# TensorE program of the AdaLN/FFN kernel: finer waits on the transposed V halves in the opening G product, and a different split of the second-sweep G chunk around the LoRA logits and the x-tile transpose

A Trainium2 kernel in raw Bass, reviewed for correctness before it was run.

## The reference

~~~python
import numpy as np
import jax
import jax.numpy as jnp
def _softmax(x, axis=-1):
    return jax.nn.softmax(x, axis=axis)
def _gelu(x):
    return jax.nn.gelu(x, approximate=True)
def _silu(x):
    return jax.nn.silu(x)
def _sigmoid(x):
    return jax.nn.sigmoid(x)
def _layernorm(x, axis=-1, eps=1e-05):
    m = jnp.mean(x, axis=axis, keepdims=True)
    v = jnp.var(x, axis=axis, keepdims=True)
    return (x - m) / jnp.sqrt(v + eps)
def _scatter_add(tgt, idx, src, axis=0):
    return tgt.at[idx].add(src)
def _segment_sum(src, seg, n):
    return jax.ops.segment_sum(src, seg, n)
kernel_name = 'mk_adaln_ffn_d1_seqx_r4_1817b6'
def setup_inputs(seed: int=0):
    np.random.seed(seed)
    _w = jnp.asarray
    def _rec_inputs():
        import jax
        import jax.numpy as jnp
        _rk = jax.random.key(seed)
        x = -0.000125 + 0.9999 * jax.random.normal(jax.random.fold_in(_rk, 1), (8, 256, 1024), jnp.float32)
        _lenS = 256 - jax.random.randint(jax.random.fold_in(_rk, 7), (8,), 0, max(1, 256 // 4) + 1, jnp.int32)
        _lenS2 = 256 - jax.random.randint(jax.random.fold_in(_rk, 8), (8,), 0, max(1, 256 // 4) + 1, jnp.int32)
        itok_B_0_7 = jax.random.randint(jax.random.fold_in(_rk, 11), (8,), 0, 8, jnp.int32)
        return (x, itok_B_0_7)
    x, itok_B_0_7 = _rec_inputs()
    def _L0_cond_setup():
        import jax, jax.numpy as jnp
        import numpy as np
        TOP_K = 2
        LANG_BIAS = 5.0
        SCALING = 32.0 / 16.0
        LANGUAGE_PAD_ID = -1
        key = jax.random.key(seed)
        ks = jax.random.split(key, 6)
        B, T, D, O, E, R = (4, 512, 1024, 1024, 8, 16)
        x = jax.random.normal(ks[0], (B, T, D), dtype=jnp.float32)
        language_ids = jax.random.randint(ks[1], (B,), 0, E).astype(jnp.int64)
        W = jax.random.normal(ks[2], (O, D), dtype=jnp.float32) * (1.0 / np.sqrt(D))
        Wr = jax.random.normal(ks[3], (E, D), dtype=jnp.float32) * (1.0 / np.sqrt(D))
        A = jax.random.normal(ks[4], (E, R, D), dtype=jnp.float32) * (1.0 / np.sqrt(D))
        Bm = jax.random.normal(ks[5], (O, R), dtype=jnp.float32) * 0.0
        Bm = jnp.broadcast_to(Bm, (E, O, R)) + jax.random.normal(ks[5], (E, O, R), dtype=jnp.float32) * 0.02
        return {'x': x, 'language_ids': language_ids, 'W': W, 'Wr': Wr, 'A': A, 'B': Bm}
    _L0_cond_all = _L0_cond_setup()
    _L0_cond_in = {k: v for k, v in _L0_cond_all.items() if k in ('W', 'Wr', 'A', 'B')}
    del _L0_cond_all
    def _L0_ffn_setup():
        import jax, jax.numpy as jnp
        import numpy as np
        IN_F = 1024
        OUT_F = 1024
        N_CLUSTERS = 64
        THRESHOLD = 0.01
        TEMPERATURE = 0.1
        BATCH, SEQ = (4, 512)
        key = jax.random.key(seed)
        k1, k2, k3, k4, k5 = jax.random.split(key, 5)
        s = 1.0 / np.sqrt(IN_F)
        return {'input': jax.random.normal(k1, (BATCH, SEQ, IN_F), dtype=jnp.float32), 'weight': jax.random.normal(k2, (OUT_F, IN_F), dtype=jnp.float32) * s, 'bias': jax.random.uniform(k3, (OUT_F,), dtype=jnp.float32, minval=-s, maxval=s), 'centroids': jax.random.normal(k4, (N_CLUSTERS, IN_F), dtype=jnp.float32) * s, 'assignments': jax.random.randint(k5, (OUT_F,), 0, N_CLUSTERS, dtype=jnp.int32)}
    _L0_ffn_all = _L0_ffn_setup()
    _L0_ffn_in = {k: v for k, v in _L0_ffn_all.items() if k in ('weight', 'bias', 'centroids', 'assignments')}
    del _L0_ffn_all
    return {'x': x, 'itok_B_0_7': itok_B_0_7, 'L0_cond_W': _L0_cond_in['W'], 'L0_cond_Wr': _L0_cond_in['Wr'], 'L0_cond_A': _L0_cond_in['A'], 'L0_cond_B': _L0_cond_in['B'], 'L0_ffn_weight': _L0_ffn_in['weight'], 'L0_ffn_bias': _L0_ffn_in['bias'], 'L0_ffn_centroids': _L0_ffn_in['centroids'], 'L0_ffn_assignments': _L0_ffn_in['assignments']}
def reference(x, itok_B_0_7, L0_cond_W, L0_cond_Wr, L0_cond_A, L0_cond_B, L0_ffn_weight, L0_ffn_bias, L0_ffn_centroids, L0_ffn_assignments):
    import jax
    import jax.numpy as jnp
    def _L0_cond_ref(x, language_ids, W, Wr, A, B):
        import jax, jax.numpy as jnp
        import numpy as np
        TOP_K = 2
        LANG_BIAS = 5.0
        SCALING = 32.0 / 16.0
        LANGUAGE_PAD_ID = -1
        base = jnp.einsum('btd,od->bto', x, W)
        E = Wr.shape[0]
        logits = jnp.einsum('btd,ed->bte', x.astype(jnp.float32), Wr.astype(jnp.float32))
        expert_targets = language_ids
        valid = expert_targets >= 0
        tgt = jnp.where(valid, expert_targets, 0)
        bias = jax.nn.one_hot(tgt, E, dtype=logits.dtype) * LANG_BIAS
        bias = jnp.where(valid[:, None], bias, 0.0)
        logits = logits + bias[:, None, :]
        topw, topi = jax.lax.top_k(logits, TOP_K)
        weights = jax.nn.softmax(topw, axis=-1)
        gates = jnp.sum(jax.nn.one_hot(topi, E, dtype=weights.dtype) * weights[..., None], axis=-2)
        gates = gates.astype(x.dtype)
        h = jnp.einsum('btd,erd->bter', x, A)
        lora_out = jnp.einsum('bter,bte,eor->bto', h, gates, B)
        return base + SCALING * lora_out
    def _L0_ffn_ref(input, weight, bias, centroids, assignments):
        import jax, jax.numpy as jnp
        import numpy as np
        IN_F = 1024
        OUT_F = 1024
        N_CLUSTERS = 64
        THRESHOLD = 0.01
        TEMPERATURE = 0.1
        BATCH, SEQ = (4, 512)
        shape = input.shape
        x = input.reshape(-1, shape[-1])
        dots = jax.nn.softmax(x @ centroids.T / TEMPERATURE, axis=-1)
        hits = dots > THRESHOLD
        query_sel = jnp.any(hits, axis=1)
        cluster_sel = jnp.any(hits, axis=0)
        row_sel = cluster_sel[assignments]
        dense = x @ weight.T + bias
        out = jnp.where(query_sel[:, None] & row_sel[None, :], dense, jnp.zeros((), dense.dtype))
        return out.reshape(*shape[:-1], -1)
    x = x + _L0_ffn_ref(_L0_cond_ref(x, itok_B_0_7, L0_cond_W, L0_cond_Wr, L0_cond_A, L0_cond_B), L0_ffn_weight, L0_ffn_bias, L0_ffn_centroids, L0_ffn_assignments)
    return x
_drawn_inputs = setup_inputs
def setup_inputs(seed=0):
    import zlib
    import numpy as np
    out = dict(_drawn_inputs(seed))
    spreads = {}
    factors = {'L0_cond_Wr': 4.992, 'L0_ffn_bias': 4.394}
    for name, (base, spread) in spreads.items():
        noise = np.random.default_rng([zlib.crc32(name.encode()), seed]).standard_normal(out[name].shape)
        drawn = base * np.exp(spread * noise) if base else spread * noise
        out[name] = jnp.asarray(drawn.astype(out[name].dtype))
    for name, factor in factors.items():
        out[name] = (out[name] * factor).astype(out[name].dtype)
    return out
~~~

## The kernel before

This version passed the check below.

Parts that the change does not touch are left out, as marked.

~~~python
from contextlib import ExitStack
import concourse.bass as bass
from concourse import mybir
ALU = mybir.AluOpType
ACT = mybir.ActivationFunctionType
AX_X = mybir.AxisListType.X
F32 = mybir.dt.float32
F32R = mybir.dt.float32r
BF16 = mybir.dt.bfloat16
I32 = mybir.dt.int32
U32 = mybir.dt.uint32
P = 128
HALF = 512
LANG_BIAS = 5.0
SCALING = 2.0
THRESHOLD = 0.01
TEMPERATURE = 0.1
def adaln_ffn_kernel(nc, x, ids, W, Wr, A, B, V, bias, cent, assign, out):
    NB, S, D = x.shape
    O = W.shape[0]
    E, R, _ = A.shape
    C = cent.shape[0]
    FO = V.shape[0]
    ER = E * R
    T = NB * S
    NT = T // P
    NPAIR = NT // 2
    KD = D // P
    KO = O // P
    KG = KD + 1
    AW = ER + E
    AWG = AW + C
    LO_A, LO_WR = AWG + C, AWG + C + ER
    F1 = HALF - C
    F2 = FO - F1
    CH = F2 // 2
    V1_TURNS, V2_TURNS = 4, KD - 2
    V1_ROWS, V2_ROWS = F1 // V1_TURNS, F2 // V2_TURNS
    TURN_V2 = V1_TURNS
    TURN_A = TURN_V2 + V2_TURNS
    TURN_PAIR = TURN_A + 1
    G_BASE = [(KG + 1) // 2, KG // 2]
    BANK = [1, 0]
    assert S == 2 * P and ER == P and KD == KO == NPAIR == 8 and FO == 2 * HALF and C < P and E <= 8
    x_t = x.rearrange("b s d -> (b s) d")
    out_t = out.rearrange("b s d -> (b s) d")
    W_t = W.rearrange("(p j) d -> p j d", j=KO)
    B_t = B.rearrange("e (p j) r -> p e (j r)", j=KO)
    xt_dram = nc.dram_tensor("xt_scratch", [NT * P, D], F32, kind="Internal").ap()
    def b_view(raw):
# ... lines 51 to 55 left out
    with ExitStack() as ctx:
        def sb(name, shape, dt, stack=ctx):
            return stack.enter_context(nc.sbuf_tensor(name, shape, dt))
        def sem(name):
            return ctx.enter_context(nc.semaphore(name))
# ... lines 61 to 103 left out
        g_lo = sb("g_lo", [P, KG, FO], F32R)
        vt2_hi = sb("vt2_hi", [P, KO, F2], F32R)
        vt2_lo = sb("vt2_lo", [P, KO, F2], F32R)
        wraw = [sb(f"wraw{b}", [P, KO, P], F32) for b in range(2)]
        w_hi = [sb(f"w{b}_hi", [P, KO, P], F32R) for b in range(2)]
        w_lo = [sb(f"w{b}_lo", [P, KO, P], F32R) for b in range(2)]
        with ExitStack() as first_sweep:
            vt1_hi = sb("vt1_hi", [P, KO, HALF], F32R, first_sweep)
            vt1_lo = sb("vt1_lo", [P, KO, HALF], F32R, first_sweep)
        xt_hi[1] = sb("xt1_hi", [P, KD, P], F32R)
        xt_lo[1] = sb("xt1_lo", [P, KD, P], F32R)
# ... lines 115 to 124 left out
        ps_turn = ctx.enter_context(nc.psum_tensor("ps_turn", [P, 2, HALF], F32))
        ps_aw = ctx.enter_context(nc.psum_tensor("ps_aw", [P, 2, HALF], F32))
        ps_out = ctx.enter_context(nc.psum_tensor("ps_out", [P, 2, FO], F32))
        ps_g = [ps_out[:, 0, c * HALF:(c + 1) * HALF] for c in range(2)]
        ps_hgt = ps_out[:, 1, 0:2 * P]
        ps_turn_v = [ps_turn, ps_out[:, 1, :].rearrange("p (h f) -> p h f", h=2)]
        LAST_PARTS = [slice(0, HALF), slice(HALF, HALF + HALF // 2), slice(HALF + HALF // 2, FO)]
        ps_last = [ps_out[:, 0, LAST_PARTS[0]], ps_out[:, 0, LAST_PARTS[1]], ps_turn[:, 0, 0:HALF // 2]]
        cent_landed = sem("cent_landed")
        small_landed = sem("small_landed")
# ... lines 135 to 146 left out
        turn_hi = [sem(f"turn_hi{h}") for h in range(2)]
        turn_lo = [sem(f"turn_lo{h}") for h in range(2)]
        w_hi_done = [sem(f"w_hi_done{b}") for b in range(2)]
        w_lo_done = [sem(f"w_lo_done{b}") for b in range(2)]
        g_ready = [sem(f"g_ready{c}") for c in range(2)]
        g_hi_done = [sem(f"g_hi_done{c}") for c in range(2)]
        g_lo_done = [sem(f"g_lo_done{c}") for c in range(2)]
# ... lines 154 to 183 left out
        ROUTER_STEPS = 14
        WARM_UP = 17
        SOFT_STEPS = 8
        block = ctx.enter_context(nc.Block())
        @block.sync
        def _(sp):
# ... lines 190 to 199 left out
            load_w(0, 0, None)
            for v in range(V1_TURNS):
                sp.dma_start(vraw[v][0:V1_ROWS, :], V[v * V1_ROWS:(v + 1) * V1_ROWS, :]).then_inc(v_landed[v], 16)
                if v == 1:
# ... lines 204 to 219 left out
            load_x(1, 1)
            def second_sweep(n, buf, visit, last=False):
                load_w(buf, visit, n)
                for c in range(2):
                    sp.wait_ge(turned[1], TURN_PAIR + 2 * n + c + 1)
                    load_x(c, c if last else 2 * n + 2 + c)
                    sp.wait_ge(xt_kept[c], 2 * n + 2)
                    sp.dma_start(xt_dram[bass.ts(2 * n + c, P), :],
                                 xt_raw[c][:].rearrange("p k t -> p (k t)")).then_inc(xt_stored[c], 16)
            second_sweep(0, 0, 5)
            with sp.Fori(0, NPAIR // 2 - 1) as i:
                second_sweep(2 * i + 1, 1, i + 5)
                second_sweep(2 * i + 2, 0, i + 6)
            second_sweep(NPAIR - 1, 1, 8, last=True)
            sp.wait_ge(g_ready[0], G_BASE[0])
            sp.wait_ge(g_ready[1], G_BASE[1])
            sp.dma_start(bias_row[:], bias.partition_broadcast(P)).then_inc(bias_landed, 16)
            def load_xt(b, tile):
# ... lines 238 to 280 left out
        def _(act):
# ... lines 282 to 300 left out
            split_w(0, 0, is_b=True)
            for v in range(V1_TURNS):
                turn_to(lambda h: vt1_hi[:, 4 * h:4 * h + 4, v * V1_ROWS:(v + 1) * V1_ROWS], v, V1_ROWS,
                        ps_turn_v[v % 2])
                if v == 1:
                    act.wait_ge(small_turned, 1)
                    copy(vt1_hi[:, :, F1:HALF],
                         ps_aw[:, 1, :].rearrange("p (k c) -> p k c", c=C)).then_inc(small_hi, 1)
            def g_block(m, bank, visit):
                act.wait_ge(g_ready[bank], visit + 1)
                copy(g_hi[:, bass.ds(m, 1), 0:F1].rearrange("p a f -> p (a f)"), ps_g[bank][:, 0:F1])
                dst = gb[:, 0:C] if isinstance(m, int) and m == 0 else \
                    aw[:, bass.ds(m - 1, 1), AW:AWG].rearrange("p a c -> p (a c)")
                copy(dst, ps_g[bank][:, F1:HALF]).then_inc(g_hi_done[bank], 1)
            split_w(1, 0)
            g_block(0, 0, 0)
            with act.Fori(0, V2_TURNS // 2) as i:
                for s in range(2):
                    act.wait_ge(g_ready[s], i + 1)
                    split_w(s, i + 1)
                    turn_to(lambda h: vt2_hi[:, 4 * h:4 * h + 4, bass.ts(2 * i + s, V2_ROWS)],
                            TURN_V2 + 2 * i + s, V2_ROWS)
                    g_block(2 * i + s + 1, 1 - s, i + s)
            act.wait_ge(g_ready[0], KD // 2)
            split_w(0, KD // 2)
            turn_to(lambda h: aw[:, 4 * h:4 * h + 4, 0:ER], TURN_A)
            act.wait_ge(small_turned, 2)
            copy(aw[:, :, ER:AW], ps_aw[:, 0, 0:KD * E].rearrange("p (k e) -> p k e", e=E)).then_inc(small_hi, 1)
            g_block(KD - 1, 1, KD // 2 - 1)
            act.wait_ge(g_ready[1], KD // 2)
            split_w(1, KD // 2, is_b=True)
            g_block(KD, 0, KD // 2)
            def g_chunk(c, m):
                bank = BANK[c]
                act.wait_ge(g_ready[bank], G_BASE[bank] + m + 1)
                copy(g_hi[:, bass.ds(m, 1), F1 + c * CH:F1 + (c + 1) * CH].rearrange("p a f -> p (a f)"),
                     ps_g[bank][:, 0:CH]).then_inc(g_hi_done[bank], 1)
# ... lines 338 to 354 left out
            def second_sweep(n, buf, visit):
# ... lines 356 to 371 left out
                if first:
                    act.wait_ge(g_ready[0], G_BASE[0])
                else:
                    act.wait_ge(g_ready[BANK[1]], G_BASE[BANK[1]] + n)
                split_w(buf, visit)
                for c in range(2):
                    g_chunk(c, n)
                    take_rest(c, n)
            second_sweep(0, 0, 5)
# ... lines 381 to 394 left out
            softmax_exp(NPAIR - 1)
            g_chunk(0, KD)
            act.wait_ge(aw_ready[1], NPAIR)
            g_chunk(1, KD)
            split_tile(1, 0, 1)
            act.wait_ge(hgt_stored, NPAIR)
# ... lines 401 to 407 left out
        def _(dve):
            def rest(dst, src, hi):
                return nc.vector.tensor_tensor(dst, src, hi.bitcast(F32), ALU.subtract)
            def turn_to(hi_of_half, lo_of_half, number, width=P, ps=ps_turn):
                for h in range(2):
                    dve.wait_ge(turn_hi[h], number + 1)
                    rest(lo_of_half(h), ps[:, h, 0:4 * width].rearrange("p (k t) -> p k t", t=width),
                         hi_of_half(h)).then_inc(turn_lo[h], 1)
            def split_w(buf, visit, is_b=False):
                dve.wait_ge(w_hi_done[buf], visit + 1)
# ... lines 418 to 426 left out
            split_w(0, 0, is_b=True)
            for v in range(V1_TURNS):
                turn_to(lambda h: vt1_hi[:, 4 * h:4 * h + 4, v * V1_ROWS:(v + 1) * V1_ROWS],
                        lambda h: vt1_lo[:, 4 * h:4 * h + 4, v * V1_ROWS:(v + 1) * V1_ROWS], v, V1_ROWS,
                        ps_turn_v[v % 2])
                if v == 1:
                    dve.wait_ge(small_hi, 1)
                    rest(vt1_lo[:, :, F1:HALF], ps_aw[:, 1, :].rearrange("p (k c) -> p k c", c=C),
                         vt1_hi[:, :, F1:HALF]).then_inc(small_lo, 1)
            def g_block(m, bank, visit):
                dve.wait_ge(g_hi_done[bank], visit + 1)
                at = (slice(None), bass.ds(m, 1), slice(0, F1))
                rest(g_lo[at].rearrange("p a f -> p (a f)"), ps_g[bank][:, 0:F1],
                     g_hi[at].rearrange("p a f -> p (a f)"))
                if isinstance(m, int) and m == 0:
                    lo, hi = gb[:, C:2 * C], gb[:, 0:C]
                else:
                    lo, hi = (aw[:, bass.ds(m - 1, 1), at:at + C].rearrange("p a c -> p (a c)") for at in (AWG, AW))
                rest(lo, ps_g[bank][:, F1:HALF], hi).then_inc(g_lo_done[bank], 1)
            split_w(1, 0)
            g_block(0, 0, 0)
            with dve.Fori(0, V2_TURNS // 2) as i:
                for s in range(2):
                    split_w(s, i + 1)
                    turn_to(lambda h: vt2_hi[:, 4 * h:4 * h + 4, bass.ts(2 * i + s, V2_ROWS)],
                            lambda h: vt2_lo[:, 4 * h:4 * h + 4, bass.ts(2 * i + s, V2_ROWS)],
                            TURN_V2 + 2 * i + s, V2_ROWS)
                    g_block(2 * i + s + 1, 1 - s, i + s)
            split_w(0, KD // 2)
# ... lines 456 to 466 left out
                                    ALU.is_equal).then_inc(setup_step, 1)
            nc.vector.tensor_scalar(as_neg[:], as_raw[:], 0.0, float(C), ALU.is_lt, ALU.mult).then_inc(setup_step, 1)
            dve.wait_ge(setup_step, 3)
            nc.vector.tensor_scalar(lang_bias[:], lang_bias[:], LANG_BIAS, None, ALU.mult).then_inc(setup_step, 1)
            nc.vector.tensor_tensor(as_neg[:], as_raw[:], as_neg[:], ALU.add).then_inc(setup_step, 1)
            dve.wait_ge(setup_step, 5)
            nc.vector.tensor_scalar(as_neg[:], as_neg[:], 0.0, float(C - 1), ALU.max, ALU.min).then_inc(setup_step, 1)
            dve.wait_ge(setup_step, 6)
            nc.vector.tensor_scalar(onehot_a[:], as_neg[:], pidx[0:C, :], None, ALU.is_equal).then_inc(setup_step, 1)
            dve.wait_ge(setup_step, 7)
            g_block(KD, 0, KD // 2)
            def g_chunk(c, m):
                bank = BANK[c]
                dve.wait_ge(g_hi_done[bank], G_BASE[bank] + m + 1)
                at = (slice(None), bass.ds(m, 1), slice(F1 + c * CH, F1 + (c + 1) * CH))
                rest(g_lo[at].rearrange("p a f -> p (a f)"), ps_g[bank][:, 0:CH],
                     g_hi[at].rearrange("p a f -> p (a f)")).then_inc(g_lo_done[bank], 1)
            def route(n):
                base = ROUTER_STEPS * n
                def add_rest(c):
                    nc.vector.tensor_tensor(hg[:, c, :], ps_aw[:, c, 0:ER], aw_rest[:, c, 0:ER],
                                            ALU.add).then_inc(router, 1)
                dve.wait_ge(rest_taken, 2 * n + 2)
                nc.vector.tensor_tensor(rl[:], ps_aw[:, :, ER:AW], aw_rest[:, :, ER:AW], ALU.add).then_inc(router, 1)
                dve.wait_ge(router, base + 1)
                nc.vector.tensor_tensor(rl[:], rl[:], lang_bias[:, bass.ds(n, 1), :].broadcast_to([P, 2, E]),
                                        ALU.add).then_inc(router, 1)
                dve.wait_ge(router, base + 2)
                add_rest(0)
                for c in range(2):
                    nc.vector.max(m8[:, c, :], rl[:, c, :]).then_inc(router, 1)
                dve.wait_ge(router, base + 5)
                nc.vector.tensor_tensor(diff[:].unsqueeze(2), m8[:, :, 1:2], m8[:, :, 0:1],
                                        ALU.subtract).then_inc(router, 1)
                for c in range(2):
                    nc.vector.max_index(idx8[:, c, :], m8[:, c, :], rl[:, c, :]).then_inc(router, 1)
                add_rest(1)
                dve.wait_ge(router, base + 8)
                nc.vector.tensor_tensor(pick[:], iota8[:].unsqueeze(1).unsqueeze(1).broadcast_to([P, 2, 2, E]),
                                        idx8[:, :, 0:2].unsqueeze(3).broadcast_to([P, 2, 2, E]),
                                        ALU.is_equal).then_inc(router, 1)
                dve.wait_ge(e2_ready, n + 1)
                nc.vector.tensor_scalar(den[:], e2[:], 1.0, 1.0 / SCALING, ALU.add, ALU.mult).then_inc(router, 1)
                dve.wait_ge(router, base + 11)
                nc.vector.reciprocal(wts[:, :, 0], den[:]).then_inc(router, 1)
                dve.wait_ge(router, base + 12)
                nc.vector.tensor_tensor(wts[:, :, 1], wts[:, :, 0], e2[:], ALU.mult).then_inc(router, 1)
                dve.wait_ge(router, base + 13)
                nc.vector.tensor_tensor(pick[:], pick[:], wts[:].unsqueeze(3).broadcast_to([P, 2, 2, E]),
                                        ALU.mult).then_inc(router, 1)
                dve.wait_ge(router, base + 14)
                nc.vector.tensor_tensor(gates[:], pick[:, :, 0, :], pick[:, :, 1, :],
                                        ALU.add).then_inc(gates_ready, 1)
                dve.wait_ge(gates_ready, n + 1)
                nc.vector.tensor_tensor(hg[:].rearrange("p c (e r) -> p c e r", r=R),
                                        hg[:].rearrange("p c (e r) -> p c e r", r=R),
                                        gates[:].unsqueeze(3).broadcast_to([P, 2, E, R]),
                                        ALU.mult).then_inc(hg_ready, 1)
            def split_hgt(n):
                dve.wait_ge(hgt_hi_done, n + 1)
                rest(hgt_lo[:], ps_hgt, hgt_hi[:]).then_inc(hgt_lo_done, 1)
                nc.vector.tensor_copy(hgt_all[:, bass.ts(n, 2 * P)], ps_hgt).then_inc(hgt_stored, 1)
            def softmax_max(n):
                dve.wait_ge(logits_rest, n + 1)
                nc.vector.tensor_tensor(logits[:], ps_aw[:, :, AW:AWG], aw_rest[:, :, 0:C], ALU.add).then_inc(soft, 1)
                dve.wait_ge(soft, SOFT_STEPS * n + 1)
                nc.vector.tensor_reduce(mx[:], logits[:], AX_X, ALU.max).then_inc(soft, 1)
                dve.wait_ge(soft, SOFT_STEPS * n + 2)
                nc.vector.tensor_scalar(negb[:], mx[:], -1.0 / TEMPERATURE, None, ALU.mult).then_inc(soft, 1)
            def softmax_hits(n):
                dve.wait_ge(exp_done, 2 * n + 2)
                nc.vector.reciprocal(rsum[:], esum[:]).then_inc(soft, 1)
                dve.wait_ge(soft, SOFT_STEPS * n + 4)
                for c in range(2):
                    nc.vector.tensor_scalar(hits[:, c, :], ex[:, c, :], rsum[:, c:c + 1], THRESHOLD,
                                            ALU.mult, ALU.is_gt).then_inc(soft, 1)
                dve.wait_ge(soft, SOFT_STEPS * n + 6)
                nc.vector.tensor_reduce(qsel[:, bass.ts(n, 2)], hits[:], AX_X, ALU.max).then_inc(soft, 1)
                nc.vector.tensor_tensor(hit_sum[:], hit_sum[:], hits[:], ALU.add).then_inc(soft, 1)
            def second_sweep(n, buf, visit):
                first = isinstance(n, int) and n == 0
                if not first:
                    route(n - 1)
                    split_hgt(n - 1)
                turn_x(0, TURN_PAIR + 2 * n)
                if not first:
                    softmax_max(n - 1)
                turn_x(1, TURN_PAIR + 2 * n + 1)
                if not first:
                    softmax_hits(n - 1)
                split_w(buf, visit)
                for c in range(2):
                    g_chunk(c, n)
            second_sweep(0, 0, 5)
            with dve.Fori(0, NPAIR // 2 - 1) as i:
                second_sweep(2 * i + 1, 1, i + 5)
                second_sweep(2 * i + 2, 0, i + 6)
            second_sweep(NPAIR - 1, 1, 8)
            route(NPAIR - 1)
            def split_tile(b, visit, tile):
                dve.wait_ge(xt_hi_done[b], visit + 1)
                rest(xt_lo[b][:], xt_raw[b][:], xt_hi[b][:]).then_inc(xt_split[b], 1)
                dve.wait_ge(hx_hi_done, tile + 1)
                rest(hx_lo[b][:], hgt_all[:, bass.ts(tile, P)], hx_hi[b][:]).then_inc(hx_lo_done, 1)
            dve.wait_ge(hgt_stored, NPAIR - 1)
            split_tile(0, 0, 0)
            split_hgt(NPAIR - 1)
            softmax_max(NPAIR - 1)
            g_chunk(0, KD)
            softmax_hits(NPAIR - 1)
            dve.wait_ge(soft, SOFT_STEPS * NPAIR)
            nc.vector.tensor_copy(hit_b[:], hit_sum[:]).then_inc(hit_ready, 1)
            g_chunk(1, KD)
            dve.wait_ge(count_ready, 1)
            nc.vector.tensor_scalar(csel[:], ps_aw[0:C, 0, 0:P], 0.0, None, ALU.is_gt).then_inc(csel_ready, 1)
            split_tile(1, 0, 1)
            dve.wait_ge(hgt_stored, NPAIR)
            def finish(b, i, cols=slice(0, FO), part=0, ps=None):
                dve.wait_ge(main_ready[b], i + 1 + part)
                nc.vector.tensor_tensor(dense[:, cols], ps_out[:, 1 - b, cols] if ps is None else ps, bias_row[:, cols],
                                        ALU.add).then_inc(added[b], 1)
                dve.wait_ge(added[b], i + 1 + part)
                nc.vector.scalar_tensor_tensor(out=dense[:, cols], in0=dense[:, cols],
                                               scalar=qsel[:, bass.ds(2 * i + b, 1)], in1=mask_row[:, cols],
                                               op0=ALU.mult, op1=ALU.mult).then_inc(masked, 1)
                dve.wait_ge(masked, 2 * i + b + 1 + part)
                dve.wait_ge(x_landed[b], 16 * (NPAIR + 1 + i))
                nc.vector.tensor_tensor(xraw[b][:, cols], dense[:, cols], xraw[b][:, cols],
                                        ALU.add).then_inc(result_done[b], 1)
            dve.wait_ge(mask_done, 1)
            dve.wait_ge(bias_landed, 16)
            finish(0, 0)
            with dve.Fori(1, NPAIR) as i:
                split_tile(0, i, 2 * i)
                dve.wait_ge(result_done[0], i)
                finish(1, i - 1)
                split_tile(1, i, 2 * i + 1)
                dve.wait_ge(result_done[1], i)
                finish(0, i)
            dve.wait_ge(result_done[0], NPAIR)
            for c, cols in enumerate(LAST_PARTS):
                finish(1, NPAIR - 1, cols, c, ps_last[c])
        @block.tensor
        def _(pe):
            def turn(src_of_k, number, rows=P, ps=ps_turn, free=None):
                sems, count = free or (turn_lo, number)
                for h in range(2):
                    if not (isinstance(count, int) and count <= 0):
                        pe.wait_ge(sems[h], count)
                    for k in range(4):
                        last = nc.tensor.transpose(ps[:, h, k * rows:(k + 1) * rows], src_of_k(4 * h + k),
                                                   ident[0:rows, 0:rows])
                    last.then_inc(turned[h], 1)
            def turn_v(buf, rows, number, **where):
                turn(lambda j: vraw[buf][0:rows, j::KO], number, rows, **where)
            def turn_tile(b, visit, number):
                pe.wait_ge(x_landed[b], 16 * (visit + 1))
                free = (turn_lo, TURN_PAIR) if isinstance(number, int) and number == TURN_PAIR else (turn_hi, number)
                turn(lambda k: xraw[b][:, k * P:(k + 1) * P], number, free=free)
            def product(dst, left, right, j0=0, j1=KO):
                for j in range(j0, j1):
                    l_hi, l_lo = left(j)
                    r_hi, r_lo = right(j)
                    nc.tensor.matmul(dst, l_hi, r_hi, start=(j == 0), stop=False)
                    nc.tensor.matmul(dst, l_hi, r_lo, start=False, stop=False)
                    last = nc.tensor.matmul(dst, l_lo, r_hi, start=False, stop=(j == KO - 1))
                return last
            pe.wait_ge(const_ready, 2)
            for _ in range(WARM_UP):
                nc.tensor.transpose(ps_aw[:, 0, 0:P], ident[:], ident[:])
            def first_turn_v(v):
                pe.wait_ge(v_landed[v], 16)
                turn_v(v, V1_ROWS, v, ps=ps_turn_v[v % 2], free=(turn_lo, v - 1))
            first_turn_v(0)
            first_turn_v(1)
            pe.wait_ge(cent_landed, 16)
            for j in range(KO):
                last = nc.tensor.transpose(ps_aw[:, 1, j * C:(j + 1) * C], cent_raw[:, j::KO], ident[0:C, 0:C])
            last.then_inc(small_turned, 1)
            first_turn_v(2)
            def g_part(buf, bank, j0, j1, cols=slice(0, HALF)):
                return product(ps_g[bank][:, cols], lambda j: (w_hi[buf][:, j, :], w_lo[buf][:, j, :]),
                               lambda j: (vt1_hi[:, j, cols], vt1_lo[:, j, cols]), j0, j1)
            def first_sweep_step(buf, visit, turn_between=None):
                pe.wait_ge(w_lo_done[buf], visit + 1)
                if not (isinstance(visit, int) and visit == 0):
                    pe.wait_ge(g_lo_done[buf], visit)
                g_part(buf, buf, 0, 4)
                if turn_between is not None:
                    turn_between()
                g_part(buf, buf, 4, KO).then_inc(g_ready[buf], 1)
            def turn_a():
                pe.wait_ge(small_landed, 32)
                turn(lambda k: a_raw[:, k * P:(k + 1) * P], TURN_A)
                for k in range(KD):
                    last = nc.tensor.transpose(ps_aw[:, 0, k * E:(k + 1) * E], wr_raw[:, k * P:(k + 1) * P],
                                               ident[0:E, 0:E])
                last.then_inc(small_turned, 1)
            V_FIRST = V1_ROWS * V1_TURNS // 2
            pe.wait_ge(w_lo_done[0], 1)
            for h in range(2):
                pe.wait_ge(turn_lo[h], V1_TURNS // 2)
            g_part(0, 0, 0, 4, slice(0, V_FIRST))
            first_turn_v(3)
            g_part(0, 0, 4, KO, slice(0, V_FIRST))
            pe.wait_ge(small_lo, 1)
            for h in range(2):
                pe.wait_ge(turn_lo[h], TURN_V2)
            g_part(0, 0, 0, KO, slice(V_FIRST, HALF)).then_inc(g_ready[0], 1)
            def v2_turn(i, s):
                pe.wait_ge(v_landed[s], 16 * (i + 2))
                turn_v(s, V2_ROWS, TURN_V2 + 2 * i + s)
            pe.wait_ge(w_lo_done[1], 1)
            g_part(1, 1, 0, 4)
            v2_turn(0, 0)
            g_part(1, 1, 4, KO).then_inc(g_ready[1], 1)
            first_sweep_step(0, 1, lambda: v2_turn(0, 1))
            with pe.Fori(1, V2_TURNS // 2) as i:
                first_sweep_step(1, i, lambda: v2_turn(i, 0))
                first_sweep_step(0, i + 1, lambda: v2_turn(i, 1))
            first_sweep_step(1, KD // 2 - 1, turn_a)
            first_sweep_step(0, KD // 2)
            def g_chunk(buf, c, j0, j1):
                return product(ps_g[BANK[c]][:, 0:CH], lambda j: (w_hi[buf][:, j, :], w_lo[buf][:, j, :]),
                               lambda j: (vt2_hi[:, j, c * CH:(c + 1) * CH], vt2_lo[:, j, c * CH:(c + 1) * CH]),
                               j0, j1)
            def token_product(c, n):
                pe.wait_ge(xt_split[c], n + 1)
                for k in range(KD):
                    nc.tensor.matmul(ps_aw[:, c, 0:2 * AWG], xt_hi[c][:, k, :], aw[:, k, :], start=(k == 0),
                                     stop=(k == KD - 1))
                    last = nc.tensor.matmul(ps_aw[:, c, 0:AWG], xt_lo[c][:, k, :], aw[:, k, 0:AWG], start=False,
                                            stop=(k == KD - 1), skip_group_check=True)
                last.then_inc(aw_ready[c], 1)
            def turn_hg(n):
                pe.wait_ge(hg_ready, n + 1)
                if not (isinstance(n, int) and n == 0):
                    pe.wait_ge(hgt_stored, n)
                for c in range(2):
                    last = nc.tensor.transpose(ps_hgt[:, c * P:(c + 1) * P], hg[:, c, :], ident[:])
                last.then_inc(hgt_ready, 1)
            def lora_logits(n):
                pe.wait_ge(hgt_lo_done, n + 1)
                for c in range(2):
                    for left, width in ((hgt_hi, 2 * C), (hgt_lo, C)):
                        last = nc.tensor.matmul(ps_aw[:, c, AW:AW + width], left[:, c * P:(c + 1) * P],
                                                gb[:, 0:width], start=False, stop=True, skip_group_check=True)
                last.then_inc(logits_ready, 1)
            def second_sweep(n, buf, visit, prev=None, tokens=True):
                if tokens:
                    turn_tile(0, n, TURN_PAIR + 2 * n)
                pe.wait_ge(w_lo_done[buf], visit + 1)
                pe.wait_ge(g_lo_done[BANK[0]], G_BASE[BANK[0]] + n)
                g_chunk(buf, 0, 0, KO).then_inc(g_ready[BANK[0]], 1)
                pe.wait_ge(g_lo_done[BANK[1]], G_BASE[BANK[1]] + n)
                if not tokens:
                    g_chunk(buf, 1, 0, 2)
                    turn_hg(prev)
                    g_chunk(buf, 1, 2, 6)
                    lora_logits(prev)
                    g_chunk(buf, 1, 6, KO).then_inc(g_ready[BANK[1]], 1)
                    return
                if prev is not None:
                    turn_hg(prev)
                g_chunk(buf, 1, 0, 4)
                if prev is not None:
                    lora_logits(prev)
                turn_tile(1, n, TURN_PAIR + 2 * n + 1)
                if prev is not None:
                    pe.wait_ge(soft, SOFT_STEPS * prev + 1)
                token_product(0, n)
                g_chunk(buf, 1, 4, KO).then_inc(g_ready[BANK[1]], 1)
                token_product(1, n)
            pe.wait_ge(small_lo, 2)
            for h in range(2):
                pe.wait_ge(turn_lo[h], TURN_PAIR)
            second_sweep(0, 1, 4)
            second_sweep(1, 0, 5, 0)
            second_sweep(2, 1, 5, 1)
            with pe.Fori(1, NPAIR // 2 - 1) as i:
                second_sweep(2 * i + 1, 0, i + 5, 2 * i)
                second_sweep(2 * i + 2, 1, i + 5, 2 * i + 1)
            second_sweep(NPAIR - 1, 0, 8, NPAIR - 2)
            second_sweep(KD, 1, 8, NPAIR - 1, tokens=False)
            def hit_counts():
                pe.wait_ge(hit_ready, 1)
                for c in range(2):
                    last = nc.tensor.matmul(ps_aw[0:C, 0, 0:P], hit_b[:, c, :], ones_b[:], start=(c == 0), stop=(c == 1))
                last.then_inc(count_ready, 1)
            def column_mask():
                pe.wait_ge(csel_ready, 1)
                for c in range(2):
                    last = nc.tensor.matmul(ps_aw[:, c, :], csel[:], onehot_a[:, c * HALF:(c + 1) * HALF],
                                            start=True, stop=True)
                last.then_inc(mask_ready, 1)
            def main_tile(b, i, first=False, last_tile=False):
                pe.wait_ge(xt_split[b], NPAIR + 1 + i)
                if not first:
                    pe.wait_ge(added[b], i)
                whole = [(slice(c * HALF, (c + 1) * HALF), ps_out[:, 1 - b, c * HALF:(c + 1) * HALF]) for c in range(2)]
                for parts in [[part] for part in zip(LAST_PARTS, ps_last)] if last_tile else [whole]:
                    for k in range(KG):
                        l_hi = xt_hi[b][:, k, :] if k < KD else hx_hi[b][:]
                        l_lo = xt_lo[b][:, k, :] if k < KD else hx_lo[b][:]
                        r = k + 1 if k < KD else 0
                        if k == KD:
                            pe.wait_ge(hx_lo_done, 2 * i + b + 1)
                        if k == KD - 1 and first and b == 0:
                            for c in range(2):
                                pe.wait_ge(g_lo_done[c], G_BASE[c] + KG)
                        for left, g in ((l_hi, g_hi), (l_hi, g_lo), (l_lo, g_hi)):
                            for cols, ps in parts:
                                last = nc.tensor.matmul(ps, left, g[:, r, cols],
                                                        start=k == 0 and g is g_hi and left is l_hi,
                                                        stop=k == KD and left is l_lo)
                        if k == 3 and first and b == 0:
                            hit_counts()
                        if k == 5 and first and b == 0:
                            column_mask()
                    last.then_inc(main_ready[b], 1)
            pe.wait_ge(hgt_stored, NPAIR)
            main_tile(0, 0, first=True)
            main_tile(1, 0, first=True)
            with pe.Fori(1, NPAIR - 1) as i:
                for b in range(2):
                    main_tile(b, i)
            main_tile(0, NPAIR - 1)
            main_tile(1, NPAIR - 1, last_tile=True)
_INS = ["x", "itok_B_0_7", "L0_cond_W", "L0_cond_Wr", "L0_cond_A", "L0_cond_B",
        "L0_ffn_weight", "L0_ffn_bias", "L0_ffn_centroids", "L0_ffn_assignments"]
def kernel(**inputs):
    import numpy as np
    import concourse.bacc as bacc
    from concourse.bass_utils import run_bass_kernel_spmd
    nc = bacc.Bacc("TRN2", target_bir_lowering=False, num_devices=1)
    arrays, args = {}, []
    for name in _INS:
        a = np.ascontiguousarray(inputs[name])
        arrays[f"in_{name}"] = a
        args.append(nc.dram_tensor(f"in_{name}", a.shape, mybir.dt.from_np(a.dtype), kind="ExternalInput").ap())
    shape = inputs["x"].shape
    out = nc.dram_tensor("out_0", shape, F32, kind="ExternalOutput").ap()
    adaln_ffn_kernel(nc, *args, out)
    r = run_bass_kernel_spmd(nc, [arrays], core_ids=[0])
    return r.results[0]["out_0"]
~~~

## The change

The change aims to keep the tensor engine from idling. In the opening G product, each half of the contraction waits only for the half of the transposed V that it reads, so the first matmuls start before the second half has been split into hi and lo parts. In the second sweep, one contraction step of the second G chunk moves from before the LoRA logits to after the second x-tile transpose. It then fills the time in which the softmax step frees `ps_aw`.

~~~diff
--- before.py
+++ after.py
@@ -663,17 +663,18 @@
                                                ident[0:E, 0:E])
                 last.then_inc(small_turned, 1)
             V_FIRST = V1_ROWS * V1_TURNS // 2
             pe.wait_ge(w_lo_done[0], 1)
-            for h in range(2):
-                pe.wait_ge(turn_lo[h], V1_TURNS // 2)
+            pe.wait_ge(turn_lo[0], V1_TURNS // 2)
             g_part(0, 0, 0, 4, slice(0, V_FIRST))
             first_turn_v(3)
+            pe.wait_ge(turn_lo[1], V1_TURNS // 2)
             g_part(0, 0, 4, KO, slice(0, V_FIRST))
             pe.wait_ge(small_lo, 1)
             for h in range(2):
-                pe.wait_ge(turn_lo[h], TURN_V2)
-            g_part(0, 0, 0, KO, slice(V_FIRST, HALF)).then_inc(g_ready[0], 1)
+                pe.wait_ge(turn_lo[h], V1_TURNS)
+                last = g_part(0, 0, 4 * h, 4 * h + 4, slice(V_FIRST, HALF))
+            last.then_inc(g_ready[0], 1)
             def v2_turn(i, s):
                 pe.wait_ge(v_landed[s], 16 * (i + 2))
                 turn_v(s, V2_ROWS, TURN_V2 + 2 * i + s)
             pe.wait_ge(w_lo_done[1], 1)
@@ -727,12 +728,13 @@
                     g_chunk(buf, 1, 6, KO).then_inc(g_ready[BANK[1]], 1)
                     return
                 if prev is not None:
                     turn_hg(prev)
-                g_chunk(buf, 1, 0, 4)
+                g_chunk(buf, 1, 0, 3)
                 if prev is not None:
                     lora_logits(prev)
                 turn_tile(1, n, TURN_PAIR + 2 * n + 1)
+                g_chunk(buf, 1, 3, 4)
                 if prev is not None:
                     pe.wait_ge(soft, SOFT_STEPS * prev + 1)
                 token_product(0, n)
                 g_chunk(buf, 1, 4, KO).then_inc(g_ready[BANK[1]], 1)
~~~

## The check

The check is the build for the chip, then a run in the instruction-level simulator with its race detector on. The run must end, and the outputs must be finite and agree with the reference within bounds. The ways it can end:

A. it passes
B. a data race: two accesses to the same memory (SBUF, PSUM or DRAM) that nothing orders, a PSUM bank conflict among them
C. a semaphore race: a wait that different increments can meet, or an increment or clear that is not ordered with a wait and can change what the wait sees
D. deadlock or hang: instructions wait on each other for ever, whether the build finds the cycle, the simulator stops, or the run times out
E. NaN or inf turns up in an output or on the way
F. wrong values: finite, but they differ from the reference by more than the check allows
G. a read of memory that was never written or still holds another tile's data, or an access out of bounds
H. the build refuses the kernel: no space, an operand or instruction that the hardware rules do not allow, or a check of the builder such as low-precision accumulation
I. the chip stops the program with an error

## The review, before the run

Sizes used: C = 64, F1 = 448, V1_ROWS = 112, V1_TURNS = TURN_V2 = 4, V_FIRST = 224, CH = 288, KO = 8.

**Opening product, columns 0:224.** `turn_to` writes half h into `vt1_hi[:, 4 * h:4 * h + 4, ...]`. DVE then writes the same slice of `vt1_lo` and does `.then_inc(turn_lo[h], 1)`. So `turn_lo[0]` covers j = 0..3 and `turn_lo[1]` covers j = 4..7.
- `g_part(0, 0, 0, 4, slice(0, V_FIRST))` reads only j = 0..3 of turns 0 and 1 (2 x 112 = 224 columns). `pe.wait_ge(turn_lo[0], V1_TURNS // 2)` is therefore enough.
- DVE waits on `turn_hi[h]` before its subtraction, so `turn_lo` also orders the ACT write of the hi part.
- The W operand is still guarded by `pe.wait_ge(w_lo_done[0], 1)`.
- The j = 4..7 part follows the new `turn_lo[1] >= 2` wait. `first_turn_v(3)` already waits for that value through `free=(turn_lo, v - 1)`.

**`first_turn_v(3)` without the earlier wait on half 1.** It writes `ps_turn_v[1]`, whose two halves are the two banks of `ps_out[:, 1, :]`. Inside `turn`, half h waits for `turn_lo[h] >= 2` before its own transposes, so each bank is free of turn 1's readers. The removed wait ordered nothing else.

**Columns 224:512.** `small_lo >= 1` covers the centroid columns 448:512. The loop waits `turn_lo[h] >= 4` and then runs j = 4h..4h+3. This has the same count as TURN_V2 and the same j order as before. `start=(j == 0)` falls only in h = 0 and `stop` only in h = 1. `last` is the final matmul, so `g_ready[0]` still gets exactly one increment. Both `turn_lo` waits precede `g_part(1, 1, 0, 4)`, which reads all 512 columns for j = 0..3.

**Accumulation bits in bank `ps_g[0]`.** The second column group's start clears the bank's written bits, as the Trainium skill's PSUM page states for a first matmul. The first group has already stopped and its data stays. The transposes in between go to other banks. This matches the old code.

**Second sweep.** The pieces become 0:3, 3:4 and 4:KO, so every j occurs once and in ascending order. Only j = 3 moves, past `lora_logits` and `turn_tile(1, ...)`.
- It writes `ps_g[BANK[1]]`, which is `ps_out[:, 0, 0:288]`. `lora_logits` and `token_product` write `ps_aw`, `turn_tile` writes `ps_turn`, and `turn_hg` writes `ps_out[:, 1, 0:256]`. No bank is shared, so the open group is not cleared and no other engine reads its bank.
- The waits on `w_lo_done[buf]` and `g_lo_done[BANK[1]]` still come first.

**Signals that now fire before j = 3.** These are `logits_ready` and `turned[h]`, so a consumer might have relied on them to free w or the G bank.
- ACT rewrites `w_hi[buf]` only after `act.wait_ge(g_ready[BANK[1]], G_BASE[BANK[1]] + n)`, which piece 4:KO raises. DVE's lo write waits for `w_hi_done`.
- ACT and DVE read the G bank only after `g_ready` and `g_hi_done`.
- SP uses `turned[1]` to refill `xraw`, which the G chunk does not read.

**Deadlock.** The moved matmuls carry no wait and no increment, so PE signals fire no later in program order than before. The opening `turn_lo[1] >= 4` wait needs turn 3, which is issued earlier. `small_lo` needs the centroid transposes, also earlier. The Fori body uses constant j bounds, so trips count as before: one `g_ready[0]` increment per visit.

**Numerics and build.** Each output gets the same products in the same order. Shapes and dtypes are unchanged. `last` is bound in the enclosing function, and the helpers keep their own locals.

**Least trust.** The moved j = 3 step deserves the least trust, because parts of ACT's second sweep are not shown. The visible `g_ready` wait in front of `split_w` closes the w buffer. `g_chunk`'s own wait closes the bank.

Chances: A 95%, B 2%, C 0.5%, D 1%, E 0.2%, F 0.7%, G 0.2%, H 0.3%, I 0.1%.

Forecast: A

## The result

The version passed the check.

## Which parts matter

Each of these was run through the same check:

- the change without its part at lines 667 to 671 (from `for h in range(2):`) of the kernel before: passed the check
- the change without its part at lines 674 to 675 (from `pe.wait_ge(turn_lo[h], TURN_V2)`) of the kernel before: passed the check
- the change without its part at lines 731 to 731 (from `g_chunk(buf, 1, 0, 4)`) of the kernel before: gave wrong values ("output 0 (8, 256, 1024): relative error 1.249e-01 (under 2e-2 is asked for); farthest at (0, 204, 853): 4.172448635101318 for 2.4874072074890137")

## Why

The change holds because every contraction step still runs once, and every wait that was loosened still covers exactly what follows it.

**Second sweep, bank `ps_g[0]`.** `BANK = [1, 0]`, so chunk 1 accumulates in `ps_g[0]`, which lies in `ps_out[:, 0, :]`. The pieces are now 0:3, 3:4 and 4:KO, so j = 0..7 occurs once. `start=(j == 0)` stays in the first piece and the closing `stop` in the last.

Between the pieces, `lora_logits` and `token_product` write `ps_aw`, and `turn_tile` writes `ps_turn`; `turn_hg` runs before the first piece. None of these touches the open group's bank. ACT and DVE read that bank only after the `g_ready[BANK[1]]` increment on piece 4:KO.

**One run decides how fragile this is.** With the part at line 731 left out, the output was wrong by 1.249e-01. The natural reading is that `g_chunk(buf, 1, 0, 4)` came back while the added `g_chunk(buf, 1, 3, 4)` stayed, so j = 3 was summed twice. The run reported wrong values and no race, as a repeated matmul is ordered like any other.

The numbers fit this reading:
- Chunk 1 covers columns 736 to 1023 (F1 + CH = 448 + 288), and the farthest error is at column 853.
- The `tokens=False` call takes another path, so seven of the eight W blocks carry the fault, along with the B block.
- One extra term in eight, over 7/8 of the blocks and 288 of 1024 columns, gives a squared error of 1/8 x 7/8 x 0.281, about 0.031 of the dense part. If x and the dense part have about equal size and the mask passes nearly everything, the relative error is sqrt(0.031 / 2), about 0.124.

The opposite slip, dropping the added line and keeping 0:3, would lose j = 3 (not run).

**Reuse of w in the second sweep.** ACT refills `w_hi[buf]` in its step n after `g_ready[BANK[1]]` reaches 5 + n. PE step n - 1, which read the same buffer, raises that value at the end of piece 4:KO. The moved j = 3 lies before that increment.

**Opening product.** DVE raises `turn_lo[h]` after writing `vt1_lo` for j = 4h..4h+3, and it first waits for ACT's hi write. `g_part(0, 0, 0, 4, slice(0, V_FIRST))` reads only j = 0..3 of turns 0 and 1, so `turn_lo[0] >= 2` covers it. For half 1, `first_turn_v(3)` already waits for `turn_lo[1] >= 2` through `free=(turn_lo, v - 1)`. The new explicit wait therefore repeats an order that already exists.

**Columns 224:512.** The loop pairs `turn_lo[h] >= 4` with j = 4h..4h+3. `last.then_inc(g_ready[0], 1)` stands outside the loop, so `g_ready[0]` rises once. Inside the loop it would rise twice and release ACT early (not run). Dropping either half's wait would leave reads of `vt1_lo` unordered (not run).

The runs without the part at 667 to 671 and without the part at 674 to 675 both passed, so the rest of the change does not depend on either of those two edits for correctness.

**Not settled.** No run shows whether any edit saves time. ACT's second sweep is partly left out of the printed code; the passing run covers it only as a whole.

## On a chip

The Trainium skill's PSUM page says that a first matmul clears the written bits of the whole 2 KiB bank in the quadrants it writes, and that misuse gives wrong numbers without an error. By the code, no foreign matmul enters the open bank between the split pieces, so the same result is expected on a chip. Nothing shown is a chip run, and whether the new order keeps the tensor engine busier there is open.

## The review in hindsight

The forecast of A was right. The step that decided it was the count "The pieces become 0:3, 3:4 and 4:KO, so every j occurs once and in ascending order." The run without the part at line 731, on the reading above, broke exactly that property; it gave wrong values.

The bank check beside it ("No bank is shared, so the open group is not cleared") closed another way the move could have gone wrong. For the opening product, the review matched each `turn_lo[h]` wait to the j range that followed it. It also saw that `first_turn_v(3)` already waits for half 1. Both fit the passing run of the whole change; the two runs with those parts left out each went back to the old waits of the part left out and do not test the new ones of that part.

It named the moved j = 3 step as the place of least trust, because parts of ACT's second sweep are not shown. Of the three removals run, only the one at line 731, which touches that step, failed, and on the reading above for a different reason. No real flaw shows.

## What to carry to other kernels

When an accumulation is cut into pieces and one piece is moved, list the index ranges over all pieces. Each step must occur once, because the run that apparently kept both the old range and the moved step finished with finite but wrong values. Then check that nothing issued between the pieces starts a group in the same PSUM bank, since a first matmul clears the written bits of the whole bank in the quadrants it writes. When a wait is narrowed to part of a buffer, match it to the exact slice that the next instructions read.
